# A change to a kernel

A Trainium2 kernel in Tile. Each change is traced through the code before it is run; then its result is given, and at the end why.

## The inputs

From the reference program:

~~~python
kernel_name = 'mk_macaron_d1_jaxref_r4_f21ebb'
_drawn_inputs = setup_inputs
def setup_inputs(seed: int=0):
    np.random.seed(seed)
    _w = jnp.asarray
    def _L0_attn_setup():
        import math
        import jax, jax.numpy as jnp
        import numpy as np
        K_TOP = 8
        D_HEAD = 32
        def causal_topk_adjacency(x, K):
            B, T, D = x.shape
            sim = jnp.einsum('btd,bsd->bts', x, x) / math.sqrt(D)
            causal = jnp.tril(jnp.ones((T, T), dtype=bool), k=-1)
            neg = jnp.finfo(sim.dtype).min
            sim_m = jnp.where(causal[None], sim, neg)
            vals, idx = jax.lax.top_k(sim_m, K)
            valid = (vals > neg).astype(x.dtype)
            b = jnp.arange(B)[:, None, None]
            t = jnp.arange(T)[None, :, None]
            A = jnp.zeros((B, T, T), x.dtype).at[b, t, idx].max(valid)
            return A
        key = jax.random.key(seed)
        ks = jax.random.split(key, 3)
        B, T, D = (2, 1024, 256)
        x = jax.random.normal(ks[0], (B, T, D), dtype=jnp.float32)
        W_q = jax.random.normal(ks[1], (D_HEAD, D), dtype=jnp.float32) * (1.0 / math.sqrt(D))
        W_k = jax.random.normal(ks[2], (D_HEAD, D), dtype=jnp.float32) * (1.0 / math.sqrt(D))
        gain = jnp.ones((D,), dtype=jnp.float32)
        bias = jnp.zeros((D,), dtype=jnp.float32)
        log_mix = jnp.zeros((), dtype=jnp.float32)
        log_scale = jnp.zeros((), dtype=jnp.float32)
        return {'x': x, 'W_q': W_q, 'W_k': W_k, 'gain': gain, 'bias': bias, 'log_mix': log_mix, 'log_scale': log_scale}
    _L0_attn_in = _L0_attn_setup()
    def _L0_ffn_setup():
        import jax, jax.numpy as jnp
        import numpy as np
        DIM = 256
        N_EXPERTS = 8
        D_FF = 512
        TOP_K = 2
        key = jax.random.key(seed)
        ks = jax.random.split(key, 5)
        s = 0.02
        return {'x': jax.random.normal(ks[0], (2, 512, DIM), dtype=jnp.float32), 'gate_w': jax.random.normal(ks[1], (N_EXPERTS, DIM), dtype=jnp.float32) * s, 'w1': jax.random.normal(ks[2], (N_EXPERTS, D_FF, DIM), dtype=jnp.float32) * s, 'w2': jax.random.normal(ks[3], (N_EXPERTS, DIM, D_FF), dtype=jnp.float32) * s, 'w3': jax.random.normal(ks[4], (N_EXPERTS, D_FF, DIM), dtype=jnp.float32) * s}
    _L0_ffn_in = _L0_ffn_setup()
    _d = {'L0_attn_x': _L0_attn_in['x'], 'L0_attn_W_q': _L0_attn_in['W_q'], 'L0_attn_W_k': _L0_attn_in['W_k'], 'L0_attn_gain': _L0_attn_in['gain'], 'L0_attn_bias': _L0_attn_in['bias'], 'L0_attn_log_mix': _L0_attn_in['log_mix'], 'L0_attn_log_scale': _L0_attn_in['log_scale'], 'L0_ffn_gate_w': _L0_ffn_in['gate_w'], 'L0_ffn_w1': _L0_ffn_in['w1'], 'L0_ffn_w2': _L0_ffn_in['w2'], 'L0_ffn_w3': _L0_ffn_in['w3']}
    _x0 = _d['L0_attn_x']
    _d['L0_attn_x'] = jax.random.normal(jax.random.fold_in(jax.random.key(seed), 1), (8, 512, 256), dtype=_x0.dtype)
    del _x0
    return _d
def setup_inputs(seed=0):
    import zlib
    import numpy as np
    out = dict(_drawn_inputs(seed))
    spreads = {'L0_attn_gain': (1.0, 0.2), 'L0_attn_bias': (0.0, 0.1)}
    factors = {'L0_ffn_gate_w': 3.228, 'L0_ffn_w1': 2.873, 'L0_ffn_w2': 2.877, 'L0_ffn_w3': 2.881}
    for name, (base, spread) in spreads.items():
        noise = np.random.default_rng([zlib.crc32(name.encode()), seed]).standard_normal(out[name].shape)
        drawn = base * np.exp(spread * noise) if base else spread * noise
        out[name] = jnp.asarray(drawn.astype(out[name].dtype))
    for name, factor in factors.items():
        out[name] = (out[name] * factor).astype(out[name].dtype)
    return out
~~~

## The kernel

This version passes the check below. Parts that the changes do not touch are left out, as marked.

~~~python
import math
from contextlib import ExitStack
import concourse.bass as bass
import concourse.tile as tile
from concourse import mybir
from concourse.masks import make_identity
from concourse._compat import with_exitstack
F32 = mybir.dt.float32
I32 = mybir.dt.int32
U32 = mybir.dt.uint32
AF = mybir.ActivationFunctionType
ALU = mybir.AluOpType
AX = mybir.AxisListType
PSUM = bass.MemoryType.PSUM
DRAM = bass.MemoryType.DRAM
P = 128
EPS = 1e-5
NEG = -3.4028234663852886e38
HIT = 3.0e38
MASKED = -1.0e9
@with_exitstack
def kernel_body(
# ... lines 23 to 35 left out
):
    nc = tc.nc
    B, T, D = x.shape
    DH = wqT.shape[1]
    E = gwT.shape[1]
    KD = D // P
    FF = wexp.shape[1] // (3 * KD)
    KF = FF // P
    NC = T // P
    NJ = B * NC
    N = B * T
    SLOTS = 256
    NH = SLOTS // P
    PAD = SLOTS
    def most_tiles(m):
        return (2 * m + E * (SLOTS - 1)) // SLOTS
    def least_full(m):
        return max((2 * m - E * (SLOTS - 1) + SLOTS - 1) // SLOTS, 0)
    NT = most_tiles(N)
    NG = NT * NH
    const = ctx.enter_context(tc.tile_pool(name="const", bufs=1))
    dram = ctx.enter_context(tc.tile_pool(name="dram", bufs=1, space=DRAM))
    wpool = ctx.enter_context(tc.tile_pool(name="wpool", bufs=3))
    work = ctx.enter_context(tc.tile_pool(name="work", bufs=2))
    small = ctx.enter_context(tc.tile_pool(name="small", bufs=4))
    route_pool = ctx.enter_context(tc.tile_pool(name="route", bufs=1))
    ps_h = ctx.enter_context(tc.tile_pool(name="ps_h", bufs=3, space=PSUM))
    ps_x = ctx.enter_context(tc.tile_pool(name="ps_x", bufs=1, space=PSUM))
    ps_y = ctx.enter_context(tc.tile_pool(name="ps_y", bufs=1, space=PSUM))
    ps_a = ctx.enter_context(tc.tile_pool(name="ps_a", bufs=3, space=PSUM))
    ident = const.tile([P, P], F32, tag="ident", name="ident")
    make_identity(nc, ident)
    ones = const.tile([P, P], F32, tag="ones", name="ones")
    nc.vector.memset(ones, 1.0)
    zeros = const.tile([P, D], F32, tag="zeros", name="zeros")
    nc.vector.memset(zeros, 0.0)
    before = const.tile([P, P], F32, tag="before", name="before")
# ... lines 73 to 75 left out
    def iota(name, shape, pattern, base=0, channel_multiplier=0):
        t = const.tile(shape, F32, tag=name, name=name)
        nc.gpsimd.iota(
            t, pattern=pattern, base=base, channel_multiplier=channel_multiplier, allow_small_or_imprecise_dtypes=True
        )
        return t
    lane_of = iota("lane_of", [P, P], [[1, P]])
    group_of = iota("group_of", [P, NG], [[1, NG]])
    cell_of = iota("cell_of", [P, NT, NH], [[0, NT], [P, NH]], channel_multiplier=1)
    falling = iota("falling", [P, E], [[-1, E]], base=E)
    row_of = iota("row_of", [P, 2, NJ], [[0, 2], [P, NJ]], base=PAD, channel_multiplier=1)
    part_of = iota("part_of", [P, 1], [[0, 1]], channel_multiplier=1)
    tile_of = iota("tile_of", [P, NT], [[1, NT]])
    HALF = B // 2 * NC
    keep = const.tile([P, E, HALF], F32, tag="keep", name="keep")
    nc.vector.memset(keep, 1.0)
    nc.vector.memset(keep[:, :, 0:1], 0.0)
    gw_sb = const.tile([P, KD, E], F32, tag="gw_sb", name="gw_sb")
    nc.scalar.dma_start(gw_sb, gwT.rearrange("(k p) e -> p k e", p=P))
    gmean = const.tile([P, E], F32, tag="gmean", name="gmean")
    pgm = ps_a.tile([P, E], F32, tag="pa", name="pgm")
# ... lines 97 to 99 left out
    gwc = const.tile([P, KD, E], F32, tag="gwc", name="gwc")
    nc.vector.tensor_sub(gwc, gw_sb, gmean.unsqueeze(1).to_broadcast([P, KD, E]))
    wkq_sb = const.tile([P, KD, P // DH, DH], F32, tag="wkq_sb", name="wkq_sb")
    for n in range(P // DH):
        nc.scalar.dma_start(wkq_sb[:, :, n, :], (wqT if n % 2 else wkT).rearrange("(k p) h -> p k h", p=P))
    gain_sb = const.tile([P, D], F32, tag="gain_sb", name="gain_sb")
    nc.scalar.dma_start(gain_sb, gain.to_broadcast([P, D]))
    bias_sb = const.tile([P, D], F32, tag="bias_sb", name="bias_sb")
    nc.scalar.dma_start(bias_sb, bias.to_broadcast([P, D]))
    mix_in = const.tile([P, 1], F32, tag="mix_in", name="mix_in")
    nc.scalar.dma_start(mix_in, log_mix.to_broadcast([P, 1]))
    scale_in = const.tile([P, 1], F32, tag="scale_in", name="scale_in")
    nc.scalar.dma_start(scale_in, log_scale.to_broadcast([P, 1]))
    mix = const.tile([P, 1], F32, tag="mix", name="mix")
    nc.scalar.activation(mix, mix_in, AF.Sigmoid)
    rest = const.tile([P, 1], F32, tag="rest", name="rest")
    nc.vector.tensor_scalar(rest, mix, -1.0, 1.0, ALU.mult, ALU.add)
    mix_gain = const.tile([P, D], F32, tag="mix_gain", name="mix_gain")
    nc.vector.tensor_scalar(mix_gain, gain_sb, mix, None, ALU.mult)
    sp_abs = const.tile([P, 1], F32, tag="sp_abs", name="sp_abs")
    nc.vector.scalar_tensor_tensor(sp_abs, scale_in, -1.0, scale_in, ALU.mult, ALU.min)
    sp_exp = const.tile([P, 1], F32, tag="sp_exp", name="sp_exp")
    nc.scalar.activation(sp_exp, sp_abs, AF.Exp)
    sp_log = const.tile([P, 1], F32, tag="sp_log", name="sp_log")
    nc.scalar.activation(sp_log, sp_exp, AF.Ln, bias=1.0)
    scale = const.tile([P, 1], F32, tag="scale", name="scale")
# ... lines 126 to 128 left out
    for i in range(2):
        t = const.tile([P, 2 * P], F32, tag=f"first{i}", name=f"first{i}")
        nc.vector.memset(t[:, P:], -MASKED)
        first.append(t)
    later = const.tile([P, P], F32, tag="later", name="later")
# ... lines 134 to 137 left out
    for i in range(2):
        t = const.tile([P, T], F32, tag=f"queries{i}", name=f"queries{i}")
        nc.vector.memset(t, 0.0)
        queries.append(t)
    def moments(mv, src, chunks, name):
        stats = small.tile([P, NC, 6], F32, tag="stats", name=f"stats_{name}_{chunks[0]}")
        for c in chunks:
            nc.vector.bn_stats(stats[:, c, :], src[:, c, :])
            nc.vector.bn_aggr(mv[:, c, :], stats[:, c, :])
    def inverse_root(y, var, name):
        n = var.shape[-1]
        v = small.tile([P, n], F32, tag="ln_v", name=f"v_{name}")
        nc.vector.tensor_scalar(v, var, EPS, None, ALU.add)
        half = small.tile([P, n], I32, tag="ln_half", name=f"half_{name}")
        nc.vector.tensor_scalar(half, v.bitcast(I32), 1, None, ALU.logical_shift_right)
        guess = small.tile([P, n], I32, tag="ln_guess", name=f"guess_{name}")
        nc.vector.tensor_scalar(guess, half, -1.0, float(0x5F3759DF), ALU.mult, ALU.add)
        last = guess.bitcast(F32)
        for i in range(3):
            a = small.tile([P, n], F32, tag="ln_a", name=f"a{i}_{name}")
            nc.vector.scalar_tensor_tensor(a, last, -0.5, v, ALU.mult, ALU.mult)
            nc.vector.tensor_mul(a, a, last)
            z = y if i == 2 else small.tile([P, n], F32, tag=f"ln_y{i}", name=f"y{i}_{name}")
            nc.vector.scalar_tensor_tensor(z, a, 1.5, last, ALU.add, ALU.mult)
            last = z
    def normalised(src, mv, y, name):
        xn = work.tile([P, NC, D], F32, tag="xn", name=f"xn_{name}", bufs=3)
        for c in range(NC):
            nc.vector.tensor_scalar(
                xn[:, c, :], src[:, c, :], mv[:, c, 0:1], y[:, c : c + 1], ALU.subtract, ALU.mult
            )
        return xn
    def transposed(xn, name):
        xnT = work.tile([P, KD, T], F32, tag="xnT", name=f"xnT_{name}", bufs=3)
        for k in range(KD):
            pt = ps_a.tile([P, 512], F32, tag="pa", name=f"pt_{name}_{k}")
            for c in range(NC):
                nc.tensor.transpose(pt[:, c * P : (c + 1) * P], xn[:, c, k * P : (k + 1) * P], ident)
            nc.scalar.copy(xnT[:, k, :], pt[:, :T])
        return xnT
    class Ffn:
        def __init__(self, name):
            self.name = name
            self.xn_d = dram.tile([PAD + N, D], F32, tag=f"xn_d_{name}", name=f"xn_d_{name}")
            self.acc_d = dram.tile([PAD + N, D], F32, tag=f"acc_d_{name}", name=f"acc_d_{name}")
            for t in (self.xn_d, self.acc_d):
                nc.scalar.dma_start(
                    t[:PAD, :].rearrange("(h p) d -> p h d", p=P), zeros.unsqueeze(1).to_broadcast([P, PAD // P, D])
                )
            def state(tag, shape):
                return const.tile(shape, F32, tag=f"{tag}_{name}", name=f"{tag}_{name}")
            self.logits = state("logits", [P, E, NJ])
            self.rstd = state("rstd", [P, NJ])
            self.count = state("count", [P, E])
            self.offset = state("offset", [P, E])
            self.table = state("table", [P, 2, NT, NH])
            self.owner = state("owner", [P, 1])
            self.full = state("full", [P, 1])
            self.done = state("done", [P, 1])
            for t in (self.count, self.offset, self.table, self.owner, self.done):
                nc.gpsimd.memset(t, 0.0)
        def gates(self, b, columns):
            pg = ps_a.tile([P, NC, E], F32, tag="pa", name=f"pg_{self.name}_{b}")
            for c in range(NC):
                for k in range(KD):
                    nc.tensor.matmul(
                        pg[:, c, :],
                        lhsT=columns[:, k, c * P : (c + 1) * P],
                        rhs=gwc[:, k, :],
                        start=(k == 0),
                        stop=(k == KD - 1),
                    )
            nc.scalar.copy(self.logits[:, :, b * NC : (b + 1) * NC], pg.rearrange("p c e -> p e c"))
    def seq_rows(t, b):
        return t[PAD + b * T : PAD + (b + 1) * T, :].rearrange("(c p) d -> p c d", p=P)
    def ffn_begin(b, src, ffn):
        name = f"{ffn.name}_{b}"
        nc.sync.dma_start(seq_rows(ffn.acc_d, b), src)
        mv = small.tile([P, NC, 2], F32, tag="mv", name=f"mv_{name}")
        columns = transposed(src, name)
        moments(mv, src, range(NC // 2), name)
        yield
        ffn.gates(b, columns)
        moments(mv, src, range(NC // 2, NC), name)
        y = ffn.rstd[:, b * NC : (b + 1) * NC]
        inverse_root(y, mv[:, :, 1], name)
        yield
        xn = normalised(src, mv, y, name)
        nc.sync.dma_start(seq_rows(ffn.xn_d, b), xn)
        yield
    sizes = {}
    def route(ffn, s0, S, select=None):
        name = f"{ffn.name}_{s0}"
        J = S * NC
        ids = most_tiles((s0 + S) * T)
        ng = ids * NH
        js = slice(s0 * NC, s0 * NC + J)
        def rt(shape, tag, dt=F32):
            n = math.prod(shape[1:])
            room = route_pool.tile([P, sizes.setdefault(tag, n)], dt, tag=tag, name=f"{tag}_{name}")
            axes = "abc"[: len(shape) - 1]
            kinds = dict(zip(axes, shape[1:]))
            return room[:, :n].rearrange(f"p ({' '.join(axes)}) -> p {' '.join(axes)}", **kinds)
        def jb(t):
            return t.unsqueeze(1).to_broadcast([P, E, J])
        def eb(t):
            return t.unsqueeze(2).to_broadcast([P, E, J])
        def over_experts(dst, src, op):
            nc.vector.tensor_reduce(dst, src.rearrange("p e j -> p j e"), AX.X, op)
        def flat(t):
            return t.rearrange("p e j -> p (e j)")
        logits = ffn.logits[:, :, js]
        picks, tops = [], []
        left = logits
        for i in range(2):
# ... lines 253 to 261 left out
            if i == 0:
                left = rt([P, E, J], "left")
                nc.vector.scalar_tensor_tensor(left, pick, NEG, logits, ALU.mult, ALU.add)
                yield
            picks.append(pick)
            tops.append(top)
        both = rt([P, E, J], "both")
        nc.vector.tensor_add(both, picks[0], picks[1])
        e2 = rt([P, J], "e2")
        nc.vector.tensor_sub(e2, tops[1], tops[0])
        nc.vector.tensor_mul(e2, e2, ffn.rstd[:, js])
        yield
        pc = ps_a.tile([P, 2, E * J], F32, tag="pa", name=f"pc_{name}")
        for i, lhsT in enumerate((before, ones)):
            nc.tensor.matmul(pc[:, i, :], lhsT=lhsT, rhs=flat(both), start=True, stop=True)
        nc.scalar.activation(e2, e2, AF.Exp)
        starts = rt([P, E, J], "starts")
        nc.vector.tensor_copy(starts, keep[:, :, :J])
        yield
        wts = rt([P, 2, J], "wts")
        den = rt([P, J], "den")
        nc.vector.tensor_scalar(den, e2, 1.0, None, ALU.add)
        nc.vector.reciprocal(den, den)
        nc.vector.tensor_scalar(wts[:, 0, :], den, 0.5, None, ALU.mult)
        nc.vector.tensor_mul(wts[:, 1, :], e2, wts[:, 0, :])
        chunk = rt([P, E, J], "chunk")
        nc.vector.tensor_copy(flat(chunk), pc[:, 1, :])
        nc.vector.tensor_add(chunk[:, :, 0], chunk[:, :, 0], ffn.count)
        upto = rt([P, E, J], "upto")
        nc.vector.tensor_tensor_scan(flat(upto), flat(starts), flat(chunk), 0.0, ALU.mult, ALU.add)
        place = rt([P, E, J], "place")
        nc.vector.tensor_sub(flat(place), flat(upto), pc[:, 1, :])
        nc.vector.tensor_add(flat(place), flat(place), pc[:, 0, :])
        yield
        rows = rt([P, S + 1, E], "rows")
        nc.vector.tensor_copy(rows[:, 0, :], ffn.count)
        nc.vector.tensor_copy(
            rows[:, 1:, :].rearrange("p s e -> p e s"), upto.rearrange("p e (s c) -> p e s c", c=NC)[:, :, :, NC - 1]
        )
        rows_i = rt([P, S + 1, E], "rows_i", I32)
        nc.vector.tensor_scalar(rows_i, rows, float(SLOTS - 1), None, ALU.add)
        tiles_i = rt([P, S + 1, E], "tiles_i", I32)
        nc.vector.tensor_scalar(tiles_i, rows_i, int(math.log2(SLOTS)), None, ALU.logical_shift_right)
        tiles = rt([P, S + 1, E], "tiles")
        nc.vector.tensor_copy(tiles, tiles_i)
        opens = rt([P, S + 1, E], "opens")
        nc.vector.tensor_copy(opens[:, 0, :], tiles[:, 0, :])
        nc.vector.tensor_sub(opens[:, 1:, :], tiles[:, 1:, :], tiles[:, :S, :])
        opened = rt([P, S + 1, E], "opened")
        nc.vector.tensor_tensor_scan(
            flat(opened), ones[:, : (S + 1) * E], flat(opens), 0.0, ALU.mult, ALU.add
        )
        yield
        def by_expert(t):
            return t.rearrange("p s e -> p e s")
        new = rt([P, S, E], "new")
        nc.vector.tensor_sub(new, opened[:, 1:, :], tiles[:, 1:, :])
        stay = rt([P, E, S + 1], "stay")
        nc.vector.memset(stay[:, :, 0:1], 0.0)
        nc.vector.tensor_scalar(stay[:, :, 1:], by_expert(opens[:, 1:, :]), 0.0, None, ALU.is_equal)
        turn = rt([P, E, S + 1], "turn")
        nc.vector.tensor_copy(turn[:, :, 0], ffn.offset)
        nc.vector.scalar_tensor_tensor(
            turn[:, :, 1:], by_expert(opens[:, 1:, :]), 0.0, by_expert(new), ALU.is_gt, ALU.mult
        )
        offs = rt([P, E, S + 1], "offs")
        nc.vector.tensor_tensor_scan(flat(offs), flat(stay), flat(turn), 0.0, ALU.mult, ALU.add)
        diff = rt([P, E, S], "diff")
        nc.vector.tensor_sub(diff, by_expert(new), offs[:, :, :S])
        until = rt([P, E, S], "until")
        nc.vector.tensor_scalar(until, by_expert(tiles[:, :S, :]), float(SLOTS), None, ALU.mult)
        nc.vector.tensor_copy(ffn.count, rows[:, S, :])
        nc.vector.tensor_copy(ffn.offset, offs[:, :, S])
        past = rt([P, S + 1, E], "past")
        nc.vector.tensor_scalar(flat(past), flat(opened), part_of, None, ALU.is_le)
        index = rt([P, 1], "index", I32)
        index_f = rt([P, 1], "index_f")
# ... lines 339 to 341 left out
        fresh = rt([P, 1], "fresh")
        nc.vector.tensor_tensor(fresh, part_of, opened[:, 0, E - 1 : E], ALU.is_ge)
        nc.vector.scalar_tensor_tensor(ffn.owner, index, fresh, ffn.owner, ALU.mult, ALU.add)
        yield
        def spread(t):
            return t.unsqueeze(3).to_broadcast([P, E, S, NC])
        by_seq = place.rearrange("p e (s c) -> p e s c", c=NC)
        dest = rt([P, E, S, NC], "dest")
        nc.vector.tensor_tensor(dest, by_seq, spread(until), ALU.is_ge)
        nc.vector.tensor_mul(dest, dest, spread(diff))
        nc.vector.tensor_add(dest, dest, spread(offs[:, :, :S]))
        nc.vector.scalar_tensor_tensor(dest, dest, float(SLOTS), by_seq, ALU.mult, ALU.add)
        slot = rt([P, 2, J], "slot", I32)
        slot_f = rt([P, 2, J], "slot_f")
        for i in range(2):
            at = rt([P, E, J], "at")
            nc.vector.tensor_mul(at, picks[i], dest.rearrange("p e s c -> p e (s c)"))
            over_experts(slot_f[:, i, :], at, ALU.add)
        nc.vector.tensor_copy(slot, slot_f)
        lane = rt([P, 2, J], "lane", I32)
# ... lines 362 to 366 left out
        value = rt([P, 2, J], "value")
        nc.vector.tensor_sub(value, row_of[:, :, js], cell)
        if select and not select.last:
            left_i = rt([P, E], "left_i", I32)
            nc.vector.tensor_scalar(left_i, rows_i[:, S, :], SLOTS - 1, None, ALU.bitwise_and)
            some = rt([P, E], "some")
            nc.vector.tensor_scalar(some, left_i, float(SLOTS - 1), None, ALU.is_lt)
            partial = rt([P, E], "partial")
            nc.vector.tensor_add(partial, offs[:, :, S], tiles[:, S, :])
            nc.vector.tensor_mul(partial, partial, some)
            nc.vector.tensor_scalar(partial, partial, -1.0, part_of, ALU.add, ALU.is_equal)
            unfilled = rt([P, 1], "unfilled")
            nc.vector.tensor_reduce(unfilled, partial, AX.X, ALU.add)
            nc.vector.tensor_tensor(ffn.full, part_of, opened[:, S, E - 1 : E], ALU.is_lt)
            nc.vector.tensor_sub(ffn.full, ffn.full, unfilled)
        yield
        pl = ps_a.tile([P, 2, ng], F32, tag="pa", name=f"pl_{name}")
        R = 4
        def chunks(t, r):
            return t.rearrange("p i j -> p (i j)")[:, r : r + R].unsqueeze(2)
        def multiply(r, in_lane, put):
            for q in range(R):
                nc.tensor.matmul(
                    pl, lhsT=in_lane[:, q, :], rhs=put[:, q, :, :ng], start=(r + q == 0), stop=(r + q == 2 * J - 1)
                )
        choice = select.choose() if select else None
        built = None
        for r in range(0, 2 * J, R):
            if built:
                multiply(*built)
            in_lane = small.tile([P, R, P], F32, tag="in_lane", name=f"in_lane_{name}_{r}", bufs=2)
            nc.vector.tensor_tensor(
                in_lane, lane_of.unsqueeze(1).to_broadcast([P, R, P]), chunks(lane, r).to_broadcast([P, R, P]),
                ALU.is_equal,
            )
            in_group = small.tile([P, R, NG], F32, tag="in_group", name=f"in_group_{name}_{r}", bufs=2)
            nc.vector.tensor_tensor(
                in_group[:, :, :ng], group_of[:, :ng].unsqueeze(1).to_broadcast([P, R, ng]),
                chunks(group, r).to_broadcast([P, R, ng]), ALU.is_equal,
            )
            put = small.tile([P, R, 2, NG], F32, tag="put", name=f"put_{name}_{r}", bufs=2)
            for n, v in enumerate((value, wts)):
                nc.vector.tensor_mul(put[:, :, n, :ng], in_group[:, :, :ng], chunks(v, r).to_broadcast([P, R, ng]))
            built = r, in_lane, put
            if choice:
                next(choice, None)
            yield
        multiply(*built)
        yield
        known = ffn.table[:, :, :ids, :]
        nc.vector.tensor_add(known, known, pl.rearrange("p n (t h) -> p n t h", h=NH))
        if select:
            yield
            yield from select.give(ids)
    class Select:
        def __init__(self, ffn, take, last, routed):
            self.ffn, self.take, self.last, self.routed = ffn, take, last, routed
            self.name = f"{ffn.name}_{len(routed)}_{take}"
        def rt(self, shape, tag):
            return route_pool.tile(shape, F32, tag=f"sel_{tag}", name=f"{tag}_{self.name}")
        def choose(self):
            ffn, take = self.ffn, self.take
            free = self.rt([P, 1], "free")
            nc.vector.tensor_scalar(free, ffn.done, -1.0, 1.0, ALU.mult, ALU.add)
            if not self.last:
                nc.vector.tensor_mul(free, free, ffn.full)
            yield
            pk = ps_a.tile([P, 1], F32, tag="pa", name=f"pk_{self.name}")
            nc.tensor.matmul(pk, lhsT=before, rhs=free, start=True, stop=True)
            yield
            rank = self.rt([P, 1], "rank")
            nc.vector.tensor_copy(rank, pk)
            self.visit = self.rt([P, NT], "visit")
            nc.vector.tensor_scalar(self.visit[:, :take], tile_of[:, :take], rank, free, ALU.is_equal, ALU.mult)
            gone = self.rt([P, 1], "gone")
            nc.vector.tensor_reduce(gone, self.visit[:, :take], AX.X, ALU.add)
            nc.vector.tensor_add(ffn.done, ffn.done, gone)
            self.owners = self.rt([P, P], "owners")
            nc.vector.tensor_scalar(self.owners, ones, ffn.owner, float(P), ALU.mult, ALU.mult)
        def give(self, ids):
            ffn, take, name = self.ffn, self.take, self.name
            pT = ps_a.tile([P, 2, NH, P], F32, tag="pa", name=f"pT_{name}")
            for n in range(2):
                for h in range(NH):
                    nc.tensor.transpose(pT[:ids, n, h, :], ffn.table[:, n, :ids, h], ident)
            yield
            tableT = self.rt([P, 2, NH, P], "tableT")
            nc.vector.tensor_copy(tableT[:ids], pT[:ids])
            yield
            po = ps_a.tile([P, 2 * NH + 1, take], F32, tag="pa", name=f"po_{name}")
            visit = self.visit[:ids, :take]
            for n in range(2):
                for h in range(NH):
                    nc.tensor.matmul(po[:, n * NH + h, :], lhsT=tableT[:ids, n, h, :], rhs=visit, start=True, stop=True)
            nc.tensor.matmul(po[:, 2 * NH, :], lhsT=self.owners[:ids, :], rhs=visit, start=True, stop=True)
            yield
            tokens, wslot, wrow = tile_lists(name, take)
            nc.vector.tensor_add(
                tokens, po[:, :NH, :], cell_of[:, :take, :].rearrange("p t h -> p h t")
            )
            nc.vector.tensor_copy(wslot, po[:, NH : 2 * NH, :])
            nc.vector.tensor_scalar(wrow, po[:, 2 * NH, :], part_of, None, ALU.add)
            self.routed += [tokens, wslot, wrow]
    def tile_lists(name, n):
        return (
            const.tile([P, NH, n], I32, tag=f"tokens_{name}", name=f"tokens_{name}"),
            const.tile([P, NH, n], F32, tag=f"wslot_{name}", name=f"wslot_{name}"),
            const.tile([P, n], I32, tag=f"wrow_{name}", name=f"wrow_{name}"),
        )
    def gather(dst, table, index):
        nc.gpsimd.indirect_dma_start(
            out=dst,
            out_offset=None,
            in_=table,
            in_offset=bass.IndirectOffsetOnAxis(ap=index.bitcast(U32), axis=0),
        )
    class ExpertTile:
        def __init__(self, name, i, ffn, tokens, routed):
            self.name, self.i, self.routed = f"{name}_{i}", i, routed
            self.xn_d, self.acc_d = (t[: PAD + tokens, :] for t in (ffn.xn_d, ffn.acc_d))
            self.w = None
        def fetch_weights(self):
            i, w = self.i, wpool.tile([P, 3 * KD * FF], F32, tag="w", name=f"w_{self.name}")
            gather(w, wexp, self.routed[2][:, i : i + 1])
            self.w1 = w[:, : KD * FF].rearrange("p (k f) -> p k f", k=KD)
            self.w3 = w[:, KD * FF : 2 * KD * FF].rearrange("p (k f) -> p k f", k=KD)
            self.w2 = w[:, 2 * KD * FF :].rearrange("p (k d) -> p k d", k=KF)
            self.w = w
        def fetch_rows(self):
            self.rows = []
            for h in range(NH):
                xr = wpool.tile([P, D], F32, tag=f"xr{h}", name=f"xr{h}_{self.name}")
                gather(xr, self.xn_d, self.routed[0][:, h, self.i : self.i + 1])
                self.rows.append(xr)
        def turn(self):
            pt = ps_x.tile([P, KD, SLOTS], F32, tag="px", name=f"ptx_{self.name}")
            for k in range(KD):
                for h in range(NH):
                    nc.tensor.transpose(pt[:, k, h * P : (h + 1) * P], self.rows[h][:, k * P : (k + 1) * P], ident)
            self.xT = work.tile([P, KD, SLOTS], F32, tag="xT", name=f"xT_{self.name}")
            nc.vector.tensor_copy(self.xT, pt)
        def up(self, f):
            if f == 0:
                self.g = work.tile([P, KF, SLOTS], F32, tag="g", name=f"g_{self.name}")
            ph = ps_h.tile([P, 2, SLOTS], F32, tag="ph", name=f"ph_{self.name}_{f}")
# ... lines 512 to 520 left out
            s = small.tile([P, SLOTS], F32, tag="silu", name=f"silu_{self.name}_{f}")
            nc.scalar.activation(s, ph[:, 0, :], AF.Silu)
            nc.vector.tensor_mul(self.g[:, f, :], s, ph[:, 1, :])
        def down(self, h):
            if h == 0:
                self.py = ps_y.tile([P, NH, D], F32, tag="py", name=f"py_{self.name}")
            for f in range(KF):
                nc.tensor.matmul(
                    self.py[:, h, :],
                    lhsT=self.g[:, f, h * P : (h + 1) * P],
                    rhs=self.w2[:, f, :],
                    start=(f == 0),
                    stop=(f == KF - 1),
                )
        def put(self, h):
            tokens, wslot, _ = self.routed
            y = work.tile([P, D], F32, tag=f"y{h}", name=f"y{h}_{self.name}", bufs=3)
# ... lines 538 to 547 left out
    def attention(b, x1):
        mv = small.tile([P, NC, 2], F32, tag="mv", name=f"mv_at_{b}")
# ... lines 550 to 552 left out
        y = small.tile([P, NC], F32, tag="ln_y", name=f"y_at_{b}")
        inverse_root(y, mv[:, :, 1], f"at_{b}")
        yield
        xn = normalised(x1, mv, y, f"at_{b}")
        own = work.tile([P, NC, D], F32, tag="own", name=f"own_{b}")
# ... lines 558 to 561 left out
        xnT = transposed(xn, f"at_{b}")
        yield
        pq = ps_a.tile([P, 512], F32, tag="pa", name=f"pq_{b}")
# ... lines 565 to 569 left out
        kq = work.tile([P, T], F32, tag="kq", name=f"kq_{b}")
# ... lines 571 to 575 left out
        after = work.tile([P, D], F32, tag="after", name=f"after_{b}")
# ... lines 577 to 581 left out
        def similar(c):
            W = (c + 1) * P
            rows = slice(c * P, W)
            psim = ps_a.tile([P, 512], F32, tag="pa", name=f"psim_{b}_{c}")
# ... lines 586 to 589 left out
            sim = work.tile([P, T], F32, tag="sim", name=f"sim_{b}_{c}")
# ... lines 591 to 596 left out
        def choose(c):
            W, sim = (c + 1) * P, sims[c]
            top = small.tile([P, 8], F32, tag="top", name=f"top_{b}_{c}")
            nc.vector.max(top, sim[:, :W])
            hit = work.tile([P, T], F32, tag="hit", name=f"hit_{b}_{c}")
            nc.vector.match_replace(hit[:, :W], top, sim[:, :W], HIT)
            nc.vector.tensor_scalar(hit[:, :W], hit[:, :W], HIT, MASKED, ALU.is_lt, ALU.mult)
            if c == 0:
                nc.vector.tensor_tensor(hit[:, :P], hit[:, :P], later, ALU.min)
            hits[c] = hit
        def score(c):
            W, hit = (c + 1) * P, hits[c]
            psc = ps_a.tile([P, 512], F32, tag="pa", name=f"psc_{b}_{c}")
            nc.tensor.matmul(psc[:, :W], lhsT=q[:, c * P : W], rhs=kq[:, :W], start=True, stop=True)
            sc = first[b % 2] if c == 0 else work.tile([P, W], F32, tag=f"sc{c}", name=f"sc_{b}_{c}")
            nmax = small.tile([P, 1], F32, tag=f"nmax{c}", name=f"nmax_{b}_{c}")
            nc.vector.tensor_tensor_reduce(
                sc[:, :W], hit[:, :W], psc[:, :W], -1.0, HIT, ALU.add, ALU.min, nmax
            )
            scores[c] = sc, nmax
        def exponential(c):
            W = max(c + 1, 2) * P
            sc, nmax = scores[c]
            ex = work.tile([P, T], F32, tag="ex", name=f"ex_{b}_{c}")
            tot = small.tile([P, 1], F32, tag=f"tot{c}", name=f"tot_{b}_{c}")
            nc.scalar.activation(ex[:, :W], sc[:, :W], AF.Exp, bias=nmax, scale=-1.0, accum_out=tot)
            exs[c] = ex, tot
        def turn(c):
            W = max(c + 1, 2) * P
            if c == 0:
                ex, tot = exs[c]
                nc.vector.scalar_tensor_tensor(tot, ex[:, P : P + 1], float(T - 2 * P), tot, ALU.mult, ALU.add)
            pt = ps_a.tile([P, 512], F32, tag="pa", name=f"pte_{b}_{c}")
            for s in range(W // P):
                nc.tensor.transpose(pt[:, s * P : (s + 1) * P], exs[c][0][:, s * P : (s + 1) * P], ident)
            exT = work.tile([P, T], F32, tag="exT", name=f"exT_{b}_{c}")
            nc.vector.tensor_scalar(exT[:, :W], pt[:, :W], 0.0, None, ALU.max)
            exTs[c] = exT
        def message(c):
            W = max(c + 1, 2) * P
            pm = ps_a.tile([P, 512], F32, tag="pa", name=f"pm_{b}_{c}")
            for s in range(W // P):
                nc.tensor.matmul(
                    pm[:, :D],
                    lhsT=exTs[c][:, s * P : (s + 1) * P],
                    rhs=after if c == 0 and s == 1 else xn[:, s, :],
                    start=(s == 0),
                    stop=(s == W // P - 1),
                )
            part = small.tile([P, 1], F32, tag="part", name=f"part_{b}_{c}")
            nc.vector.reciprocal(part, exs[c][1])
            nc.vector.tensor_scalar(part, part, 0.0, rest, ALU.max, ALU.mult)
            msg = work.tile([P, D], F32, tag="msg", name=f"msg_{b}_{c}")
            nc.vector.scalar_tensor_tensor(msg, pm[:, :D], part, gain_sb, ALU.mult, ALU.mult)
            nc.vector.tensor_add(own[:, c, :], own[:, c, :], msg)
        steps = (similar, choose, score, exponential, turn, None, message)
        for j in range(NC + len(steps) - 1):
            for lag in (1, 3, 6, 4, 2, 0):
                if 0 <= j - lag < NC:
                    steps[lag](j - lag)
            yield
        finishing.append((b, finish(b, x1, own)))
    def finish(b, x1, own):
        nc.scalar.activation(own, own, AF.Gelu)
        yield
        nc.vector.scalar_tensor_tensor(x1, own, scale, x1, ALU.mult, ALU.add)
        yield
        yield from ffn_begin(b, x1, second)
    first_ffn, second = Ffn("f1"), Ffn("f2")
    QUARTER = 2
    for half in range(2):
        rows = range(half * B // 2, (half + 1) * B // 2)
        for b in rows:
            columns = work.tile([P, KD, T], F32, tag="xnT", name=f"columns_{b}", bufs=3)
            nc.sync.dma_start(columns, xT[b])
            first_ffn.gates(b, columns)
        for q in range(0, len(rows), QUARTER):
            mv = small.tile([P, QUARTER, NC, 2], F32, tag="mv_x", name=f"mv_x_{half}_{q}")
            some = []
            for i, b in enumerate(rows[q : q + QUARTER]):
                xb = work.tile([P, NC, D], F32, tag="xin", name=f"xin_{b}", bufs=4)
                nc.sync.dma_start(xb, x[b].rearrange("(c p) d -> p c d", p=P))
                nc.sync.dma_start(seq_rows(first_ffn.acc_d, b), xb)
                moments(mv[:, i], xb, range(NC), f"x_{b}")
                some.append((b, xb))
            b = some[0][0]
            y = first_ffn.rstd[:, b * NC : (b + QUARTER) * NC]
            inverse_root(y, mv[:, :, :, 1].rearrange("p q c -> p (q c)"), f"x_{b}")
            shift = small.tile([P, QUARTER * NC], F32, tag="shift", name=f"shift_{b}")
            nc.vector.scalar_tensor_tensor(
                shift, mv[:, :, :, 0].rearrange("p q c -> p (q c)"), -1.0, y, ALU.mult, ALU.mult
            )
            for i, (b, xb) in enumerate(some):
                xn = work.tile([P, NC, D], F32, tag="xn", name=f"xn_f1_{b}", bufs=3)
                for c in range(NC):
                    j = i * NC + c
                    nc.scalar.activation(
                        xn[:, c, :], xb[:, c, :], AF.Identity, bias=shift[:, j : j + 1], scale=y[:, j : j + 1]
                    )
                nc.sync.dma_start(seq_rows(first_ffn.xn_d, b), xn)
        for _ in route(first_ffn, rows[0], len(rows)):
            pass
    tokens, wslot, wrow = tile_lists("f1", NT)
    spread = route_pool.tile([P, NT], F32, tag="spread", name="spread")
    nc.vector.tensor_scalar(spread[:NT], ident[:NT, :NT], first_ffn.owner[:NT], float(P), ALU.mult, ALU.mult)
    pw = ps_a.tile([P, NT], F32, tag="pa", name="pw")
    nc.tensor.matmul(pw, lhsT=ones[:NT, :], rhs=spread[:NT], start=True, stop=True)
    nc.vector.tensor_scalar(wrow, pw, part_of, None, ALU.add)
    nc.vector.tensor_add(
        tokens, first_ffn.table[:, 0].rearrange("p t h -> p h t"), cell_of.rearrange("p t h -> p h t")
    )
    nc.vector.tensor_copy(wslot, first_ffn.table[:, 1].rearrange("p t h -> p h t"))
    tiles = [ExpertTile("f1", i, first_ffn, N, [tokens, wslot, wrow]) for i in range(NT)]
    passes, done = [], 0
    for s0, s1 in ((0, B // 2), (B // 2, B // 2 + 2), (B // 2 + 2, B)):
        last = s1 == B
        take = NT - done if last else least_full(s1 * T) - done
        passes.append((s0, s1 - s0, Select(second, take, last, [])))
        tiles += [ExpertTile(f"f2_{s0}", i, second, s1 * T, passes[-1][2].routed) for i in range(take)]
        if not last:
            done, before_last = done + take, s1
    passes = {s0 + n: (s0, n, select) for s0, n, select in passes}
    AHEAD = 3
    WAIT = 2
    waiting = []
    routing, finishing = [], []
    at = 0
    def begun():
        for b in range(B):
            while not waiting or waiting[0][0] > at:
                yield
            yield from attention(b, waiting.pop(0)[1])
    attending = begun()
    apart = const.tile([P, 1], F32, tag="apart", name="apart")
    def finish_on():
        if finishing:
            b, steps = finishing[0]
            next(steps, None)
            if steps.gi_frame is None:
                finishing.pop(0)
                if b + 1 in passes:
                    routing.append(route(second, *passes[b + 1]))
    def route_on():
        if routing and next(routing[0], None) is None and routing[0].gi_frame is None:
            routing.pop(0)
    def side():
        route_on()
        finish_on()
        next(attending, None)
    fetched = 0
    def fetch(last):
        nonlocal fetched
        while fetched < min(last + 1, len(tiles)) and tiles[fetched].routed:
            if tiles[fetched].w is None:
                tiles[fetched].fetch_weights()
            tiles[fetched].fetch_rows()
            fetched += 1
    def complete_rows(k):
        nonlocal loaded, stored
        while loaded < B and k + 1 >= most_tiles((loaded + 1) * T):
            x1 = work.tile([P, NC, D], F32, tag="x1", name=f"x1_{loaded}", bufs=3)
            load = nc.sync.dma_start(x1, seq_rows(first_ffn.acc_d, loaded))
            tc.add_to_no_dep_group("complete rows", load.ins)
            waiting.append((k + WAIT, x1))
            loaded += 1
        while stored < B and k >= NT + done and k + 1 - NT >= min(
            done + most_tiles((stored + 1) * T), most_tiles(max(stored + 1, before_last) * T)
        ):
            store = nc.sync.dma_start(
                out[stored].rearrange("(p c) d -> p (c d)", p=P),
                second.acc_d[PAD + stored * T : PAD + (stored + 1) * T, :].rearrange("(p c) d -> p (c d)", p=P),
# ... lines 768 to 774 left out
        for at, t in enumerate(tiles):
# ... lines 776 to 811 left out
):
# ... lines 813 to 815 left out
    def up(w):
        e, f, d = w.shape
        return np.asarray(w).transpose(0, 2, 1).reshape(e, d // P, P, f).transpose(0, 2, 1, 3).reshape(e * P, -1)
# ... lines 819 to 834 left out
    args = [
        nc.dram_tensor(k, a.shape, mybir.dt.from_np(a.dtype), kind="ExternalInput").ap() for k, a in arrays.items()
    ]
    args.append(nc.dram_tensor("out_0", x.shape, F32, kind="ExternalOutput").ap())
# ... lines 839 to 843 left out
~~~

## The check

Each version is built for the chip and then run in the instruction-level simulator with its race detector on. The run must end, and the outputs must be finite and agree with the reference within bounds. A version can fail by a data race, a semaphore race, a deadlock, NaN or inf, wrong values, a read of memory that it has not written, or a refusal by the build. The simulator fills memory that was never written with NaN and refuses most reads of bytes that still belong to an earlier tile. Tile gives a tile its slot at its first write; tiles of one tag take their slots in the order in which the code first writes them, while other ready work may be reordered; a deadlock over slots is found when the kernel is built.

## Change 1, to the kernel above

~~~diff
--- before.py
+++ after.py
@@ -226,7 +226,7 @@
         nc.sync.dma_start(seq_rows(ffn.xn_d, b), xn)
         yield
     sizes = {}
-    def route(ffn, s0, S, select=None):
+    def route(ffn, s0, S, select=None, lanes=nc.vector):
         name = f"{ffn.name}_{s0}"
         J = S * NC
         ids = most_tiles((s0 + S) * T)
@@ -269,21 +269,13 @@
         nc.vector.tensor_add(both, picks[0], picks[1])
         e2 = rt([P, J], "e2")
         nc.vector.tensor_sub(e2, tops[1], tops[0])
-        nc.vector.tensor_mul(e2, e2, ffn.rstd[:, js])
         yield
         pc = ps_a.tile([P, 2, E * J], F32, tag="pa", name=f"pc_{name}")
         for i, lhsT in enumerate((before, ones)):
             nc.tensor.matmul(pc[:, i, :], lhsT=lhsT, rhs=flat(both), start=True, stop=True)
-        nc.scalar.activation(e2, e2, AF.Exp)
         starts = rt([P, E, J], "starts")
         nc.vector.tensor_copy(starts, keep[:, :, :J])
         yield
-        wts = rt([P, 2, J], "wts")
-        den = rt([P, J], "den")
-        nc.vector.tensor_scalar(den, e2, 1.0, None, ALU.add)
-        nc.vector.reciprocal(den, den)
-        nc.vector.tensor_scalar(wts[:, 0, :], den, 0.5, None, ALU.mult)
-        nc.vector.tensor_mul(wts[:, 1, :], e2, wts[:, 0, :])
         chunk = rt([P, E, J], "chunk")
         nc.vector.tensor_copy(flat(chunk), pc[:, 1, :])
         nc.vector.tensor_add(chunk[:, :, 0], chunk[:, :, 0], ffn.count)
@@ -292,6 +284,8 @@
         place = rt([P, E, J], "place")
         nc.vector.tensor_sub(flat(place), flat(upto), pc[:, 1, :])
         nc.vector.tensor_add(flat(place), flat(place), pc[:, 0, :])
+        nc.vector.tensor_mul(e2, e2, ffn.rstd[:, js])
+        nc.scalar.activation(e2, e2, AF.Exp)
         yield
         rows = rt([P, S + 1, E], "rows")
         nc.vector.tensor_copy(rows[:, 0, :], ffn.count)
@@ -312,6 +306,12 @@
             flat(opened), ones[:, : (S + 1) * E], flat(opens), 0.0, ALU.mult, ALU.add
         )
         yield
+        wts = rt([P, 2, J], "wts")
+        den = rt([P, J], "den")
+        nc.vector.tensor_scalar(den, e2, 1.0, None, ALU.add)
+        nc.vector.reciprocal(den, den)
+        nc.vector.tensor_scalar(wts[:, 0, :], den, 0.5, None, ALU.mult)
+        nc.vector.tensor_mul(wts[:, 1, :], e2, wts[:, 0, :])
         def by_expert(t):
             return t.rearrange("p s e -> p e s")
         new = rt([P, S, E], "new")
@@ -395,7 +395,7 @@
             if built:
                 multiply(*built)
             in_lane = small.tile([P, R, P], F32, tag="in_lane", name=f"in_lane_{name}_{r}", bufs=2)
-            nc.vector.tensor_tensor(
+            lanes.tensor_tensor(
                 in_lane, lane_of.unsqueeze(1).to_broadcast([P, R, P]), chunks(lane, r).to_broadcast([P, R, P]),
                 ALU.is_equal,
             )
@@ -663,50 +663,115 @@
         yield
         yield from ffn_begin(b, x1, second)
     first_ffn, second = Ffn("f1"), Ffn("f2")
-    QUARTER = 2
-    for half in range(2):
-        rows = range(half * B // 2, (half + 1) * B // 2)
-        for b in rows:
-            columns = work.tile([P, KD, T], F32, tag="xnT", name=f"columns_{b}", bufs=3)
-            nc.sync.dma_start(columns, xT[b])
-            first_ffn.gates(b, columns)
-        for q in range(0, len(rows), QUARTER):
-            mv = small.tile([P, QUARTER, NC, 2], F32, tag="mv_x", name=f"mv_x_{half}_{q}")
-            some = []
-            for i, b in enumerate(rows[q : q + QUARTER]):
-                xb = work.tile([P, NC, D], F32, tag="xin", name=f"xin_{b}", bufs=4)
-                nc.sync.dma_start(xb, x[b].rearrange("(c p) d -> p c d", p=P))
-                nc.sync.dma_start(seq_rows(first_ffn.acc_d, b), xb)
-                moments(mv[:, i], xb, range(NC), f"x_{b}")
-                some.append((b, xb))
-            b = some[0][0]
-            y = first_ffn.rstd[:, b * NC : (b + QUARTER) * NC]
-            inverse_root(y, mv[:, :, :, 1].rearrange("p q c -> p (q c)"), f"x_{b}")
-            shift = small.tile([P, QUARTER * NC], F32, tag="shift", name=f"shift_{b}")
-            nc.vector.scalar_tensor_tensor(
-                shift, mv[:, :, :, 0].rearrange("p q c -> p (q c)"), -1.0, y, ALU.mult, ALU.mult
-            )
-            for i, (b, xb) in enumerate(some):
-                xn = work.tile([P, NC, D], F32, tag="xn", name=f"xn_f1_{b}", bufs=3)
-                for c in range(NC):
-                    j = i * NC + c
-                    nc.scalar.activation(
-                        xn[:, c, :], xb[:, c, :], AF.Identity, bias=shift[:, j : j + 1], scale=y[:, j : j + 1]
-                    )
-                nc.sync.dma_start(seq_rows(first_ffn.xn_d, b), xn)
-        for _ in route(first_ffn, rows[0], len(rows)):
-            pass
-    tokens, wslot, wrow = tile_lists("f1", NT)
-    spread = route_pool.tile([P, NT], F32, tag="spread", name="spread")
-    nc.vector.tensor_scalar(spread[:NT], ident[:NT, :NT], first_ffn.owner[:NT], float(P), ALU.mult, ALU.mult)
-    pw = ps_a.tile([P, NT], F32, tag="pa", name="pw")
-    nc.tensor.matmul(pw, lhsT=ones[:NT, :], rhs=spread[:NT], start=True, stop=True)
-    nc.vector.tensor_scalar(wrow, pw, part_of, None, ALU.add)
-    nc.vector.tensor_add(
-        tokens, first_ffn.table[:, 0].rearrange("p t h -> p h t"), cell_of.rearrange("p t h -> p h t")
-    )
-    nc.vector.tensor_copy(wslot, first_ffn.table[:, 1].rearrange("p t h -> p h t"))
-    tiles = [ExpertTile("f1", i, first_ffn, N, [tokens, wslot, wrow]) for i in range(NT)]
+    lists = tile_lists("f1", NT)
+    tiles = [ExpertTile("f1", i, first_ffn, N, lists) for i in range(NT)]
+    AHEAD = 3
+    class All:
+        last = True
+        def choose(self):
+            yield
+            spread = route_pool.tile([P, NT], F32, tag="spread", name="spread")
+            nc.vector.tensor_scalar(spread[:NT], ident[:NT, :NT], first_ffn.owner[:NT], float(P), ALU.mult, ALU.mult)
+            yield
+            pw = ps_a.tile([P, NT], F32, tag="pa", name="pw")
+            nc.tensor.matmul(pw, lhsT=ones[:NT, :], rhs=spread[:NT], start=True, stop=True)
+            yield
+            nc.vector.tensor_scalar(lists[2], pw, part_of, None, ALU.add)
+            for i in range(AHEAD):
+                yield
+                tiles[i].fetch_weights()
+        def give(self, ids):
+            tokens, wslot, _ = lists
+            nc.vector.tensor_add(
+                tokens, first_ffn.table[:, 0].rearrange("p t h -> p h t"), cell_of.rearrange("p t h -> p h t")
+            )
+            nc.vector.tensor_copy(wslot, first_ffn.table[:, 1].rearrange("p t h -> p h t"))
+            yield
+    room = FF * 3 // T
+    columns = []
+    for b in range(B):
+        if b % room == 0:
+            w = wpool.tile([P, 3 * KD * FF], F32, tag="w", name=f"columns_{b}")
+        columns.append(
+            w[:, b % room * KD * T : (b % room + 1) * KD * T].rearrange("p (k t) -> p k t", k=KD)
+        )
+    xin, mv_x = [], {}
+    def load(b):
+        xb = work.tile([P, NC, D], F32, tag="xin", name=f"xin_{b}", bufs=4)
+        nc.sync.dma_start(xb, x[b].rearrange("(c p) d -> p c d", p=P))
+        xin.append(xb)
+    def stats(b):
+        if b % 2 == 0:
+            mv_x[b // 2] = small.tile([P, 2, NC, 2], F32, tag="mv_x", name=f"mv_x_{b}")
+        moments(mv_x[b // 2][:, b % 2], xin[b], range(NC), f"x_{b}")
+        nc.sync.dma_start(seq_rows(first_ffn.acc_d, b), xin[b])
+    shifts = {}
+    def deviation(q):
+        mv = mv_x[q]
+        y = first_ffn.rstd[:, 2 * q * NC : 2 * (q + 1) * NC]
+        inverse_root(y, mv[:, :, :, 1].rearrange("p q c -> p (q c)"), f"x_{q}")
+        shifts[q] = small.tile([P, 2 * NC], F32, tag="shift", name=f"shift_{q}")
+        nc.vector.scalar_tensor_tensor(
+            shifts[q], mv[:, :, :, 0].rearrange("p q c -> p (q c)"), -1.0, y, ALU.mult, ALU.mult
+        )
+    def normalise(b):
+        xn = work.tile([P, NC, D], F32, tag="xn", name=f"xn_f1_{b}", bufs=3)
+        for c in range(NC):
+            nc.scalar.activation(
+                xn[:, c, :], xin[b][:, c, :], AF.Identity, bias=shifts[b // 2][:, b % 2 * NC + c :][:, :1],
+                scale=first_ffn.rstd[:, b * NC + c :][:, :1],
+            )
+        nc.sync.dma_start(seq_rows(first_ffn.xn_d, b), xn)
+        if b + 4 < B:
+            load(b + 4)
+    begin = [
+        [],
+        [(stats, 0)],
+        [(stats, 1), (deviation, 0)],
+        [(stats, 2), (normalise, 0)],
+        [(stats, 3), (normalise, 1)],
+        [(deviation, 1)],
+        [(stats, 4), (normalise, 2)],
+        [(normalise, 3)],
+        [],
+        [(stats, 5)],
+        [(deviation, 2)],
+        [(normalise, 4)],
+        [],
+        [(normalise, 5)],
+        [],
+        [],
+        [(stats, 6)],
+        [],
+        [],
+        [],
+        [],
+        [],
+        [],
+        [(stats, 7), (deviation, 3)],
+        [(normalise, 6)],
+        [(normalise, 7)],
+    ]
+    with tc.manual_schedule():
+        for b in range(B):
+            nc.sync.dma_start(columns[b].rearrange("p k t -> p (k t)"), xT[b].rearrange("p k t -> p (k t)"))
+            if b % 2 and len(xin) < 4:
+                load(len(xin))
+        halves = [
+            route(first_ffn, 0, B // 2, lanes=nc.gpsimd),
+            route(first_ffn, B // 2, B // 2, select=All(), lanes=nc.gpsimd),
+        ]
+        at = 0
+        while halves or at < len(begin):
+            for f, b in begin[at] if at < len(begin) else ():
+                f(b)
+            if at < B:
+                first_ffn.gates(at, columns[at])
+            if at >= B // 2 and halves:
+                next(halves[0], None)
+                if halves[0].gi_frame is None:
+                    halves.pop(0)
+            at += 1
     passes, done = [], 0
     for s0, s1 in ((0, B // 2), (B // 2, B // 2 + 2), (B // 2 + 2, B)):
         last = s1 == B
@@ -716,7 +781,6 @@
         if not last:
             done, before_last = done + take, s1
     passes = {s0 + n: (s0, n, select) for s0, n, select in passes}
-    AHEAD = 3
     WAIT = 2
     waiting = []
     routing, finishing = [], []
~~~

### Trace

1. Hunks in order.
 - `route` gains `lanes=nc.vector`.
 - The product of `e2` with `ffn.rstd` and the `Exp` move behind the `place` lines. `wts` and `den` move behind the `opened` scan (tags e2, wts, den of `route_pool`, one slot each).
 - The `in_lane` compare goes to `lanes` (tag in_lane, two slots).
 - The first phase is rewritten. Columns live in `wpool` tag w, `xin` has four slots, and the tables are `mv_x`, `shifts` and `begin`. Class `All` is new, and everything runs under `tc.manual_schedule()`, where written order is taken as engine order. `AHEAD` moves up.

2. Constants. B=8, T=512, D=256, KD=2 and NC=4, so NJ=32 and N=4096. FF=512 follows from w holding 3*KD*FF=3072 floats. `most_tiles(4096)` is 10232//256=39, so NT=39 and NG=78; `most_tiles(2048)` is 6136//256=23. `room` is 1536//512=3.

3. Columns. `w[:, b % room * KD * T : ...]` gives b=0 bytes 0..4095, b=2 floats 2048..3071 (the end of the tile), and b=7 floats 1024..2047 of the third tile. New tiles come at b=0, 3 and 6: three tiles on three slots. The last third of tile three is unwritten; does anyone read it? `gates(at, columns[at])` reads only its own 1024-float slice, and at stops at 7. Both sides of the load flatten (k t) in the same order, so the layout matches the old `columns` load.

4. `xin`. The first loop calls `load(len(xin))` at b=1,3,5,7, giving entries 0..3. Then `normalise(b)` loads b+4: entry 4 at step 3, 5 at step 4, 6 at step 6, 7 at step 7. Readers are stats(4) at 6, stats(5) at 9, stats(6) at 16 and stats(7) at 23. Each list entry exists before use, and `normalise(4)` loads nothing because 8 < 8 is false.

5. Deviations. `begin` has 26 entries, with six empty ones at 17..22. dev 0 at 2 follows stats 0 and 1; dev 1 at 5 follows stats 2 and 3 (steps 3 and 4); dev 2 at 10 follows 4 and 5; dev 3 stands after stats 7 in step 23. The normalisations come at 3, 4, 6, 7, 11, 13, 24 and 25, each after its deviation. The slice `shifts[b // 2][:, b % 2 * NC + c :][:, :1]` for b=7, c=3 is column 7 of 8; `rstd` is then column 31 of 32. No index leaves its tile.

6. Does route read `logits` or `rstd` early? The first half starts at step 4, after gates 0..3. By the printed yields: first pick at 4, second at 5, `pc` at 6, and `nc.vector.tensor_mul(e2, e2, ffn.rstd[:, js])` at 7, where dev 1 was at 5. The move matters for the second half. Tiles are counted at 8, `wts` at 9, slots at 10, the eight chunk rounds at 11..18, the last multiply at 19, and the table add with the end at 20. The second half begins at 21 and reaches the product at 24, after dev 3 at 23. That margin is one step; a yield in the omitted lines 253 to 261 would only delay the read. The write is therefore in program order before the read, and Tile adds the wait.

7. The moved `wts`. Writer at 9, first reader outside the moved block `chunks(v, r)` at 11. `den` reads `e2` after ScalarE's `Exp` from 7, a tracked dependence. For `second` the same order holds within one generator, and routes are taken one at a time through `routing[0]`, so one slot suffices. The single slot's previous readers are earlier in the text as well.

8. `in_lane` on GpSimd. Operands are `lane_of`, `lane` and `in_lane`, all SBUF; the Trainium skill's GPSIMD page forbids PSUM to that engine, and none is present. `lane` begins as I32 and lines 362 to 366 are omitted, so the dtype passed to the compare cannot be read off; the skill does not say that a mixed-dtype compare is refused there, and its ordinary elementwise path is fp32. The values are below 128, exact either way. Shape is [P,4,128] with broadcast steps of 0. Slots: round r=8 needs the multiply of r=0, which `multiply(*built)` issues in the round before. The partitions of each core are its own, so no cross-core read arises inside the compare. The refusal risk stays small but open.

9. `All.choose` gets one `next` per round, eight in all. Trip 1 stops at the bare yield; trip 2 writes `spread`; trip 3 issues `pw`; trip 4 writes `lists[2]` and yields; trips 5, 6 and 7 fetch weights 0, 1 and 2. Seven suffice. `first_ffn.owner` was finished by the second half's step 26, and rounds start at 28. `pw` uses a pa bank beside `pl`, two of three, while the gates have long ended.

10. Can the gathers into w hang? They take the three column slots, whose last readers are the gates at steps 2, 5 and 7. Those are earlier on TensorE than any second-half matmul, and their stops do not depend on GpSimd's gathers. The later `fetch` sees `w` set and gathers rows only, so the three tiles are not fetched twice.

11. `give` runs after `known` is added and writes tokens and weights for all 39 tiles (ids=39). Its generator ends on the following `next`, `gi_frame` becomes None and the loop leaves. `tiles` inside `All` is the outer list; route's `tiles` is local. The old names `tokens, wslot, wrow` are now `lists`, and the printed users go through `self.routed`.

12. A queue cycle? Sync order is eight columns interleaved with four loads, then stats and xn stores, and reloads. `load(4)` waits for normalise(0), moments and the acc_d store of xin[0], all written earlier. `xn` has three slots: normalise(3) waits for the store of xn 0, issued at step 3. ScalarE's gate copies from gate 3 on stand behind normalise(0), which waits for dev 0 on VectorE, which waits only on loads. Every wait points backwards in the text, so no cycle forms. In PSUM, gates use one pa slot each and the first half's `pc` reads end at step 7.

13. DRAM. Row gathers of `xn_d` come after the block, behind the stores of step 25, and `xn_d` is a pool tile with tracked accesses. Space does not grow: the tags w, xin, xn, mv_x and shift keep their sizes, and xnT loses a user.

14. Weighing. No certain fault was found. The riskiest new accesses are the `rstd` read at step 24, closed by `(stats, 7), (deviation, 3)` at 23, and the GpSimd compare, whose int32 operand could meet a build rule. The forecast is that the version passes.

Verdict before the run: it passes the check (chance of passing: 82 in 100).

### Result

The version was refused by the build.

~~~text
AssertionError: tensor_tensor on nc.gpsimd: is_equal with in0 dt.float32, in1 dt.int32 and out dt.float32 has no Pool-engine datapath: with a floating-point out the Pool engine runs only pow, or add, subtract and mult on floating-point inputs (neuron-cc: NCC_IBIR766 "the Pool engine only supports pow/add/subtract/mult for float TensorTensor", or NCC_IXCG966 / NCC_IXCG083 when in0 is a 32- or 64-bit integer); use nc.vector.tensor_tensor
  line 904, in kernel: kernel_body(tc, *args)
  line 771, in kernel_body: next(halves[0], None)
  line 398, in route: lanes.tensor_tensor(
~~~

## Trying a fix

The message refuses `is_equal` in a `tensor_tensor` on `nc.gpsimd`: in0 is float32 (`lane_of`), in1 int32 (`lane`), out float32 (`in_lane`). With a floating-point out that engine takes only pow, or add, subtract and mult on floating-point inputs. Step 8 weighed only the mixed dtypes; a float `lane` would leave `is_equal` refused too. The change set this off by passing `lanes=nc.gpsimd` to both `route` calls, which reach `lanes.tensor_tensor(` at the first chunk round. The repair tried here puts the compare on an engine that has it. Dropping the argument in both calls lets the default `nc.vector` serve, as the passing version did with the same operands; the new order, early fetches and column tiles stay. `in_group` is already on `nc.vector`; no other printed Pool compare exists.

~~~diff
--- before.py
+++ after.py
@@ -759,6 +759,6 @@
                 load(len(xin))
         halves = [
-            route(first_ffn, 0, B // 2, lanes=nc.gpsimd),
-            route(first_ffn, B // 2, B // 2, select=All(), lanes=nc.gpsimd),
+            route(first_ffn, 0, B // 2),
+            route(first_ffn, B // 2, B // 2, select=All()),
         ]
         at = 0
~~~

Both routes now issue the compare on VectorE, where `second`'s routes and the passing version have it, so the refusal goes. Shapes, slots and values are unchanged. The remaining risk is code the build had not yet reached: the later chunk rounds, `All`, the three early gathers into tag w, and the written order under `tc.manual_schedule()`. The recounted order puts deviation 3 at step 23 before the `rstd` read at 24, and every wait points backwards, so a pass is likely. Chance of passing: 86 in 100.

The patched version passed the check.

The run confirms that with the compare on `nc.vector` the build accepts the version and the check ends clean; it was not run on a chip. The fault is cured. Given up is the compare's move to GpSimd, and `lanes` stays as a parameter that no printed call sets. The forecast's `rstd` read "at 24", like the `route` step numbers in steps 6 and 9 of the trace, counts only printed yields, while `route` has left-out lines; a yield in them could only make that read later, still behind deviation 3. The pass does not fix the numbers. No run tested the reordered hunks alone.

## Why change 1 failed

The rule comes from the build's message: for a `tensor_tensor` with a floating-point output, the operation itself has to be one that the Pool engine runs, and no compare is among them. The message also asks for floating-point inputs of add, subtract and mult. Before the change the compare was written on `nc.vector`, so the rule did not reach it.

The trace in hindsight. Step 8 visited the right instruction and let it go. It checked memory, shapes and values, and asked only about a mixed-dtype compare, not whether Pool has `is_equal` at all for a float output. The dtype of `lane` did not decide it: `ALU.is_equal` stands in the call and `in_lane` is printed as F32, and those two are enough for the refusal. Step 14 named the compare as a risk, again only for its int32 operand, and forecast a pass.

The step numbers for `route` in steps 6 and 9, among them the product at 24, "step 26" for `first_ffn.owner` and the rounds at 28, count only the printed yields, and `route` has omitted lines, so they are likely rather than certain. The pass of the patched version does not fix them either.

To carry over. When a change moves an elementwise instruction from VectorE to GpSimd, check its operation together with the output and input dtypes against what the Pool engine runs: by this message, a `tensor_tensor` with a floating-point output is left with pow, or add, subtract and mult on floating-point inputs, and no compare.
